# Vision state-space block with four-direction selective scan, attention and fp8 feed-forward

A Trainium2 kernel in raw Bass, and a series of changes to it. Each change is traced through the code, then its result is given.

The kernel runs in three phases, inputs, scan and outputs, and each phase gives every engine that it uses its own instruction queue, ordered against the other queues by semaphores. Every semaphore is first raised by `CREDIT`, and `done(count)` adds the same 64, so a wait for a zero or negative count passes at once. In `phase_scan` a loop goes over 32 sequences of four chunks, and each chunk holds 24 state tiles that are exponentiated by ScalarE, scanned by VectorE, weighted by VectorE and GpSimd and summed by TensorE into `py`. While chunk n is scanned, chunk n + 1 is prepared: the PSUM tensor `pp` holds in turn the `xdbl` product, the step product and the softplus sum for each half. ScalarE copies the sum to `delta`, VectorE multiplies it by `u` into `du`, and the sync queue stores both to `a.dd` and loads them back replicated into `rep`.

## The inputs

The reference program's inputs, by name, type and shape:

~~~text
x: float32 [8, 96, 64, 64]
L0_conv_ln1_w: float32 [96]
L0_conv_ln1_b: float32 [96]
L0_conv_in_proj_w: float32 [384, 96]
L0_conv_conv_w: float32 [192, 1, 3, 3]
L0_conv_conv_b: float32 [192]
L0_conv_x_proj_w: float32 [4, 38, 192]
L0_conv_dt_projs_w: float32 [4, 192, 6]
L0_conv_dt_projs_b: float32 [4, 192]
L0_conv_A_logs: float32 [4, 192, 16]
L0_conv_Ds: float32 [4, 192]
L0_conv_out_norm_w: float32 [192]
L0_conv_out_norm_b: float32 [192]
L0_conv_out_proj_w: float32 [96, 192]
L0_conv_skip_scale: float32 [96]
L0_conv_skip_scale2: float32 [96]
L0_conv_ln2_w: float32 [96]
L0_conv_ln2_b: float32 [96]
L0_conv_cab1_w: float32 [32, 96, 3, 3]
L0_conv_cab1_b: float32 [32]
L0_conv_cab2_w: float32 [96, 32, 3, 3]
L0_conv_cab2_b: float32 [96]
L0_conv_ca1_w: float32 [3, 96]
L0_conv_ca1_b: float32 [3]
L0_conv_ca2_w: float32 [96, 3]
L0_conv_ca2_b: float32 [96]
L1_attn_Wqkv: float32 [96, 288]
L1_attn_bqkv: float32 [288]
L1_attn_Wff: float32 [96, 96]
L1_attn_bff: float32 [96]
L1_ffn_W1: float32 [384, 96]
L1_ffn_b1: float32 [384]
L1_ffn_W2: float32 [96, 384]
L1_ffn_b2: float32 [96]
~~~

## The kernel

This version passes the check below. Parts that the changes do not touch are left out, as marked.

~~~python
from collections import namedtuple
from contextlib import ExitStack
import concourse.bass as bass
from concourse import mybir
ALU = mybir.AluOpType
ACT = mybir.ActivationFunctionType
F32 = mybir.dt.float32
BF16 = mybir.dt.bfloat16
F16 = mybir.dt.float16
FP8 = mybir.dt.float8e5
B, C, H, W = 8, 96, 64, 64
L = H * W
DI = 192
HALF = DI // 2
N = 16
R = 6
K = 4
WS = 8
XD = R + 2 * N
PT = 512
NT = L // PT
T = 1024
NC = L // T
J = 4
NS = DI * N // 128
PW = W + 2
HEADS = 6
FF = 4 * C
FT = FF // 128
EPS = 1e-5
CREDIT = 64
SEMAPHORES = """
# ... lines 33 to 41 left out
attended xq_made f_centered f_squared f_log f_var y1_made up_done h8_made o1_made down_done x_rstd
y_rstd t_rstd f_rstd bias_ready y_scaled xs_made o2_made y2_made passed u_loaded0 u_loaded1 skip_loaded
bc_stored bc_loaded0 bc_loaded1 bc_loaded2 bc_loaded3 dd_stored rep_loaded0 rep_loaded1 a_picked skipped
added hc_dve hc_pool
"""
def done(count):
    return count + CREDIT
def phase_inputs(nc, a):
    with ExitStack() as ctx:
        sb = lambda name, shape, dt=F32: ctx.enter_context(nc.sbuf_tensor(name, shape, dt))
        psum = lambda name, shape: ctx.enter_context(nc.psum_tensor(name, shape, F32))
        S = a.sems
# ... lines 54 to 59 left out
        X = sb("p1_x", [C, 4, PT])
        SQ, RS, XN = sb("p1_sq", [C, 2, PT]), sb("p1_rs", [C, 2, PT]), sb("p1_xn", [C, 2, PT])
        P = sb("p1_image", [C, 2, PW, PW])
        Z = sb("p1_z", [C, 2, L])
        A = sb("p1_conv", [C, 2, H, W])
        U = sb("p1_u", [C, K, L])
# ... lines 66 to 73 left out
        NW = 16 * len(loads)
        block = ctx.enter_context(nc.Block())
        @block.sync
        def _(sp):
            for dst, src in loads:
                sp.dma_start(dst[:], src[:]).then_inc(S.w1_loaded, 16)
            with sp.Fori(0, B) as b:
                for t in range(NT):
                    sp.wait_ge(S.centered, done(b * NT + t + 1 - 4))
                    sp.dma_start(X[:, t % 4, :], a.x[b, :, t * PT:(t + 1) * PT]).then_inc(x_loaded[t % 4], 16)
                sp.wait_ge(S.z_silu, done(b + 1))
                sp.dma_start(a.zs[b], Z[:, :, :]).then_inc(S.z_stored, 16)
                for h in range(2):
                    for k in (0, 2, 1, 3):
                        sp.wait_ge(u_made[k], done((b * 2 + h + 1) * (NT if k < 2 else 1)))
                        sp.dma_start(a.u[b, k, :, :, h, :].rearrange("c p t -> p c t"),
                                     U[:, k, :].rearrange("p (c t) -> p c t", c=NC)).then_inc(u_stored[k], 16)
            sp.wait_ge(S.z_stored, done(16 * B))
            for k in range(K):
                sp.wait_ge(u_stored[k], done(16 * B * 2))
        @block.tensor
        def _(pe):
            pe.wait_ge(S.w1_loaded, done(NW))
            for j in range(4):
                last = nc.tensor.matmul(po[:, 0, j:j + 1], w_in[:, j * C:(j + 1) * C], ln_b[:, :],
                                        start=True, stop=True)
            last.then_inc(S.bias1_ready, 1)
            pe.wait_ge(S.w1_scaled, done(2))
            with pe.Fori(0, B) as b:
                def centre(t):
                    n = b * NT + t
                    pe.wait_ge(x_loaded[t % 4], done((b * 2 + t // 4 + 1) * 16))
                    pe.wait_ge(S.normed, done(n - 1))
                    nc.tensor.matmul(pc[:, t % 2, :], center[:, :], X[:, t % 4, :],
                                     start=True, stop=True).then_inc(S.centered, 1)
                def variance(t):
                    n = b * NT + t
                    pe.wait_ge(S.squared, done(n + 1))
                    pe.wait_ge(S.rstd, done(n - 1))
                    nc.tensor.matmul(pv[:, t % 2, :], mean[:, :], SQ[:, t % 2, :],
                                     start=True, stop=True).then_inc(S.var, 1)
                def project(t):
                    n = b * NT + t
                    pe.wait_ge(S.normed, done(n + 1))
                    for j in range(4):
                        pe.wait_ge(S.evacuated, done((n - 1) * 4 + j + 1))
                        nc.tensor.matmul(po[:, j, :], w_in_ln[:, j * C:(j + 1) * C], XN[:, t % 2, :],
                                         start=True, stop=True).then_inc(S.projected, 1)
                centre(0)
                for t in range(NT):
                    if t + 1 < NT:
                        centre(t + 1)
                    variance(t)
                    if t > 0:
                        project(t - 1)
                project(NT - 1)
# ... lines 130 to 137 left out
                def square(t):
                    n = b * NT + t
                    act.wait_ge(S.centered, done(n + 1))
                    act.wait_ge(S.var, done(n - 1))
                    nc.scalar.activation(SQ[:, t % 2, :], pc[:, t % 2, :], ACT.Square).then_inc(S.squared, 1)
# ... lines 143 to 190 left out
        def _(dve):
            nc.vector.memset(P[:, :, :, :], 0.0).then_inc(S.p1_zeroed, 1)
            nc.vector.memset(eps[:, :], EPS).then_inc(S.p1_zeroed, 1)
            dve.wait_ge(S.w1_loaded, done(NW))
            nc.vector.tensor_scalar(w_in_ln[:, :], w_in[:, :], ln_w[:, 0:1], None,
                                    ALU.mult).then_inc(S.w1_scaled, 1)
            with dve.Fori(0, B) as b:
                def normalise(t):
                    n = b * NT + t
                    dve.wait_ge(S.rstd, done(n + 1))
                    dve.wait_ge(S.projected, done((n - 1) * 4))
                    nc.vector.tensor_tensor(XN[:, t % 2, :], pc[:, t % 2, :], RS[:, t % 2, :],
                                            ALU.mult).then_inc(S.normed, 1)
                def convolve(t):
                    top, end = max(WS * t - 1, 0), H if t == NT - 1 else WS * t + WS - 1
                    dve.wait_ge(S.evacuated, done((b * NT + t + 1) * 4))
                    if t == 0:
                        dve.wait_ge(S.u_made0, done(b * 2 * NT))
                        dve.wait_ge(S.u_made1, done(b * 2 * NT))
                    for tap in range(9):
                        for h in range(2):
                            src = P[:, h, top + tap // 3:end + tap // 3, tap % 3:tap % 3 + W]
                            if tap == 0:
                                op = nc.vector.tensor_scalar(A[:, h, top:end], src, conv_w[:, h, 0:1], None, ALU.mult)
                            else:
                                dve.wait_ge(S.convolved, done((b * NT + t) * 18 + tap * 2 + h - 1))
                                op = nc.vector.scalar_tensor_tensor(A[:, h, top:end], src, conv_w[:, h, tap:tap + 1],
                                                                    A[:, h, top:end], ALU.mult, ALU.add)
                            op.then_inc(S.convolved, 1)
                for t in range(NT):
                    normalise(t)
                    if t > 0:
                        convolve(t - 1)
                convolve(NT - 1)
                for h in range(2):
                    for k in range(2):
                        dve.wait_ge(u_made[k], done((b * 2 + h + 1) * NT))
                        dve.wait_ge(u_stored[k + 2], done((b * 2 + h) * 16))
                        nc.vector.tensor_copy(U[:, k + 2, :], U[:, k, ::-1]).then_inc(u_made[k + 2], 1)
def phase_scan(nc, a):
    with ExitStack() as ctx:
        sb = lambda name, shape, dt=F32: ctx.enter_context(nc.sbuf_tensor(name, shape, dt))
        psum = lambda name, shape: ctx.enter_context(nc.psum_tensor(name, shape, F32))
        S = a.sems
        BK = B * K
# ... lines 236 to 238 left out
        w_x, w_dt, b_dt = sb("w_x", [HALF, 2, XD]), sb("w_dt", [XD, DI]), sb("b_dt", [HALF, 2])
        w_skip = sb("w_skip", [HALF, 2, HALF])
        u = sb("u", [HALF, 2, 2, T])
        xdbl = sb("xdbl", [XD, T])
        E, LG, RL = (sb(n, [HALF, T]) for n in ("E", "LG", "RL"))
        W1 = sb("W1", [HALF + 1, T])
        delta, du = sb("delta", [HALF, T]), sb("du", [HALF, T])
        rep = sb("rep", [128, 2, 2, 3, T])
        BC = sb("BC", [128, 2, 4, T])
        dBu = sb("dBu", [128, 4, T])
        h = sb("h", [128, 2, T])
        hC = sb("hC", [128, 6, T])
        carry = sb("carry", [128, NS])
        y = sb("y", [HALF, 2, T])
        pd = psum("pd", [128, 2, T])
        py, pp = psum("py", [128, T]), psum("pp", [128, T])
        loads = [(a_neg, a.a_log), (fold, a.fold), (eye, a.eye), (neg, a.neg)]
        NW = 16 * len(loads)
        t2 = lambda t: slice(t * PT, (t + 1) * PT)
        rep_loaded = [S.rep_loaded0, S.rep_loaded1]
        bc_loaded = [S.bc_loaded0, S.bc_loaded1, S.bc_loaded2, S.bc_loaded3]
        y_stored = [S.y_stored0, S.y_stored1]
        u_loaded = [S.u_loaded0, S.u_loaded1]
        def where(i):
            half, rest = divmod(i, NS // 2)
            r, g = divmod(rest, 3)
            return half, r, g
        def carries(bk, c, i):
            return (bk * (NC - 1) + c) * NS + i + 1
        def at(bk, c, i):
            return bk * NC + c + i // NS, i % NS
        block = ctx.enter_context(nc.Block())
        def chunk_loop(eng, body):
            with eng.Fori(0, BK - 1) as bk:
                for c in range(NC):
                    body(bk, c, NC)
            for c in range(NC):
                body(BK - 1, c, NC - 1 - c)
        @block.sync
        def _(sp):
            for dst, src in loads:
                sp.dma_start(dst[:], src[:]).then_inc(S.w2_loaded, 16)
            def load_weights(bk):
                sp.wait_ge(S.pe_dt, done(bk * NC * 2))
                sp.sem_inc(S.passed, 1)
                sp.wait_ge(S.relu_made, done(bk * NC * 2))
                sp.sem_inc(S.passed, 1)
                for dst, src in ((w_x, a.w_x), (w_dt, a.w_dt), (b_dt, a.b_dt)):
                    sp.dma_start(dst[:], src[bk]).then_inc(S.wk_loaded, 16)
            def load_skip(bk):
                sp.wait_ge(S.skipped, done(bk * NC * 2))
                sp.sem_inc(S.passed, 1)
                sp.dma_start(w_skip[:], a.w_skip[bk]).then_inc(S.skip_loaded, 16)
            def load_u(m, s):
                sp.wait_ge(S.skipped, done((m - 1) * 2))
                sp.sem_inc(S.passed, 1)
                sp.wait_ge(S.du_made, done((m - 1) * 2))
                sp.sem_inc(S.passed, 1)
                sp.dma_start(u[:, s, :, :], a.u_flat[m]).then_inc(u_loaded[s], 16)
            def store_bc(m, s):
                sp.wait_ge(S.x_dbl_copied, done(m + 1))
                sp.sem_inc(S.passed, 1)
                for r in range(4):
                    sp.wait_ge(bc_loaded[r], done((m - 1) * 64))
                    sp.sem_inc(S.passed, 1)
                sp.dma_start(a.bc[s], xdbl[R:XD, :]).then_inc(S.bc_stored, 16)
            def load_bc(m, s, r):
                sp.wait_ge(S.bc_stored, done((m + 1) * 16))
                sp.sem_inc(S.passed, 1)
                sp.wait_ge(S.dbu, done((m - 1) * NS + NS // 2 + 3 * r + 3))
                sp.sem_inc(S.passed, 1)
                sp.wait_ge(S.hc_dve, done((m - 1) * 16 + 8 + 2 * r + 2))
                sp.sem_inc(S.passed, 1)
                sp.wait_ge(S.hc_pool, done((m - 1) * 8 + 4 + r + 1))
                sp.sem_inc(S.passed, 1)
                for j in range(4):
                    sp.dma_start(BC[32 * j:32 * j + 32, :, r, :],
                                 a.bc_rows[s, :, 4 * r + j, :].partition_broadcast(32)).then_inc(bc_loaded[r], 16)
            def store_prep(m, half):
                sp.wait_ge(rep_loaded[half], done(m * 64))
                sp.sem_inc(S.passed, 1)
                sp.wait_ge(S.delta_made, done(m * 2 + half + 1))
                sp.sem_inc(S.passed, 1)
                sp.dma_start(a.dd[half, 0], delta[:, :]).then_inc(S.dd_stored, 16)
                sp.wait_ge(S.du_made, done(m * 2 + half + 1))
                sp.sem_inc(S.passed, 1)
                sp.dma_start(a.dd[half, 1], du[:, :]).then_inc(S.dd_stored, 16)
            def load_rep(m, half):
                sp.wait_ge(S.dd_stored, done((m * 2 + half + 1) * 32))
                sp.sem_inc(S.passed, 1)
                sp.wait_ge(S.exped, done((m - 1) * NS + (half + 1) * NS // 2))
                sp.sem_inc(S.passed, 1)
                sp.wait_ge(S.dbu, done((m - 1) * NS + (half + 1) * NS // 2))
                sp.sem_inc(S.passed, 1)
                for j in range(4):
                    sp.dma_start(rep[32 * j:32 * j + 32, half, :, :, :].rearrange("d x g t -> d (x g) t"),
                                 a.dd[half].rearrange("x (g d) t -> d (x g) t", g=3)).then_inc(rep_loaded[half], 16)
            def store_y(n, half):
                sp.wait_ge(S.y_made, done(n * 2 + half + 1))
                sp.sem_inc(S.passed, 1)
                sp.dma_start(a.y_flat[n, :, half, :], y[:, half, :]).then_inc(y_stored[half], 16)
            load_weights(0)
            load_skip(0)
            load_u(0, 0)
            load_u(1, 1)
            store_bc(0, 0)
            for r in range(3):
                load_bc(0, 0, r)
            store_prep(0, 0)
            load_rep(0, 0)
            def body(bk, c, left):
                n, s = bk * NC + c, c % 2
                store_prep(n, 1)
                load_rep(n, 1)
                load_bc(n, s, 3)
                if left:
                    store_bc(n + 1, 1 - s)
                if c > 0:
                    store_y(n - 1, 1)
                if left:
                    store_prep(n + 1, 0)
                    load_rep(n + 1, 0)
                store_y(n, 0)
                if left:
                    if left >= 2:
                        load_u(n + 2, s)
                    if c == NC - 1:
                        load_skip(bk + 1)
                    for r in range(3):
                        load_bc(n + 1, 1 - s, r)
                if c == NC - 2 and left == NC:
                    load_weights(bk + 1)
                if c == NC - 1:
                    store_y(n, 1)
            chunk_loop(sp, body)
            for half in range(2):
                sp.wait_ge(y_stored[half], done(16 * BK * NC))
        @block.tensor
        def _(pe):
            mm = nc.tensor.matmul
            def make_x_dbl(m, s):
                pe.wait_ge(u_loaded[s], done((m - s + 2) * 8))
                pe.wait_ge(S.wk_loaded, done((m // NC + 1) * 48))
                pe.wait_ge(S.delta_made, done(m * 2))
                pe.wait_ge(S.du_made, done(m * 2))
                for t in range(2):
                    for half in range(2):
                        last = mm(pp[0:XD, t2(t)], w_x[:, half, :], u[:, s, half, t2(t)],
                                  start=(half == 0), stop=(half == 1))
                last.then_inc(S.pe_x, 1)
            def make_step(m, half):
                if half == 0:
                    pe.wait_ge(S.x_dbl_copied, done(m + 1))
                else:
                    pe.wait_ge(S.delta_made, done(m * 2 + 1))
                    pe.wait_ge(S.du_made, done(m * 2 + 1))
                for t in range(2):
                    last = mm(pp[0:HALF, t2(t)], w_dt[:, half * HALF:(half + 1) * HALF], xdbl[:, t2(t)],
                              start=True, stop=True)
                last.then_inc(S.pe_dt, 1)
            def add_up(m, half):
                pe.wait_ge(S.relu_made, done(m * 2 + half + 1))
                pe.wait_ge(S.w_made, done(m * 2 + half + 1))
                for t in range(2):
                    mm(pp[0:HALF, t2(t)], neg[:, :], W1[:, t2(t)], start=True, stop=False)
                    mm(pp[0:HALF, t2(t)], eye[:, :], E[:, t2(t)], start=False, stop=False)
                    if t == 0:
                        pe.wait_ge(S.ln_made, done(m * 2 + half + 1))
                    mm(pp[0:HALF, t2(t)], eye[:, :], LG[:, t2(t)], start=False, stop=False)
                    last = mm(pp[0:HALF, t2(t)], eye[:, :], RL[:, t2(t)], start=False, stop=True)
                last.then_inc(S.added, 1)
            def skip(n, s, half):
                if half == 0:
                    pe.wait_ge(S.skip_loaded, done((n // NC + 1) * 16))
                for t in range(2):
                    last = mm(py[0:HALF, t2(t)], w_skip[:, half, :], u[:, s, half, t2(t)],
                              start=False, stop=False, skip_group_check=True)
                last.then_inc(S.skipped, 1)
            def reduce_states(n, j):
                if j % 4 == 0:
                    pe.wait_ge(S.y_made, done(n * 2 + j // 4))
                pe.wait_ge(S.hc_dve, done((n * 8 + j) * 2 + 2))
                pe.wait_ge(S.hc_pool, done(n * 8 + j + 1))
                for t in range(2):
                    for g in range(3):
                        last = mm(py[32 * g:32 * g + 32, t2(t)], fold[:, :], hC[:, j % 2 * 3 + g, t2(t)],
                                  start=(j % 4 == 0), stop=(j % 4 == 3), skip_group_check=True)
                last.then_inc(S.reduced, 1)
            pe.wait_ge(S.w2_loaded, done(NW))
            pe.wait_ge(S.w2_cast, done(1))
            make_x_dbl(0, 0)
            make_step(0, 0)
            add_up(0, 0)
            make_step(0, 1)
            add_up(0, 1)
            def body(bk, c, left):
                n, s = bk * NC + c, c % 2
                for j in range(8):
                    if left and j == 0:
                        make_x_dbl(n + 1, 1 - s)
                    if left and j == 1:
                        make_step(n + 1, 0)
                    if left and j == 4:
                        make_step(n + 1, 1)
                    reduce_states(n, j)
                    if j % 4 == 1:
                        skip(n, s, j // 4)
                    if left and j == 2:
                        add_up(n + 1, 0)
                    if left and j == 6:
                        add_up(n + 1, 1)
            chunk_loop(pe, body)
        @block.scalar
        def _(act):
            go = nc.scalar.activation
            def pick_a(bk):
                act.wait_ge(S.exped, done(bk * NC * NS))
                act.sem_inc(S.passed, 1)
                go(a_now[:, :], a_neg[:, bk % K, :], ACT.Identity).then_inc(S.a_picked, 1)
                act.wait_ge(S.a_picked, done(bk + 1))
            def expo(n, i):
                half, r, g = where(i)
                if r == 0 and g == 0:
                    act.wait_ge(rep_loaded[half], done((n + 1) * 64))
                if (g + 1) % 3 == 2:
                    act.wait_ge(S.scanned, done(n * NS + i - 1))
                else:
                    act.wait_ge(S.hc_dve, done((n * 8 + i // 3) * 2 + (1 if g == 2 else 0)))
                go(pd[:, i % 2, :], rep[:, half, 0, g, :], ACT.Exp,
                   scale=a_now[:, i:i + 1]).then_inc(S.exped, 1)
            def save_state(bk, c, i):
                half, r, g = where(i)
                n = bk * NC + c
                if g == 2:
                    act.wait_ge(S.scanned, done(n * NS + i + 1))
                    src = h[:, i // 3 % 2, T - 1:T]
                else:
                    act.wait_ge(S.hc_dve, done((n * 8 + i // 3) * 2 + g + 1))
                    src = pd[:, i % 2, T - 1:T]
                go(carry[:, i:i + 1], src, ACT.Identity).then_inc(S.carried, 1)
                if g < 2:
                    act.wait_ge(S.carried, done(carries(bk, c, i)))
            def copy_x_dbl(m):
                act.wait_ge(S.pe_x, done(m + 1))
                act.wait_ge(S.bc_stored, done(m * 16))
                act.wait_ge(S.pe_dt, done(m * 2))
                go(xdbl[:, :], pp[0:XD, :], ACT.Identity).then_inc(S.x_dbl_copied, 1)
            def absolute(m, half):
                act.wait_ge(S.pe_dt, done(m * 2 + half + 1))
                act.wait_ge(S.added, done(m * 2 + half))
                go(E[:, :], pp[0:HALF, :], ACT.Abs, bias=b_dt[:, half:half + 1]).then_inc(S.abs_made, 1)
            def exp_abs(m, half):
                act.wait_ge(S.abs_made, done(m * 2 + half + 1))
                go(E[:, :], E[:, :], ACT.Exp, scale=-1.0).then_inc(S.e_made, 1)
            def relu(m, half):
                go(RL[:, :], pp[0:HALF, :], ACT.Relu, bias=b_dt[:, half:half + 1]).then_inc(S.relu_made, 1)
            def one_plus(m, half):
                act.wait_ge(S.e_made, done(m * 2 + half + 1))
                go(W1[0:HALF, :], E[:, :], ACT.Identity, bias=1.0).then_inc(S.w_made, 1)
            def log(m, half):
                act.wait_ge(S.w_made, done(m * 2 + half + 1))
                go(LG[:, :], W1[0:HALF, :], ACT.Ln).then_inc(S.ln_made, 1)
            def copy_delta(m, half):
                act.wait_ge(S.added, done(m * 2 + half + 1))
                act.wait_ge(S.dd_stored, done((m * 2 + half) * 32))
                go(delta[:, :], pp[0:HALF, :], ACT.Identity).then_inc(S.delta_made, 1)
            def copy_y(n, half):
                act.wait_ge(S.reduced, done(n * 8 + half * 4 + 4))
                act.wait_ge(y_stored[half], done(n * 16))
                go(y[:, half, :], py[0:HALF, :], ACT.Identity).then_inc(S.y_made, 1)
            nc.scalar.preload_act_table_set("natural_log_exp_and_others")
            act.wait_ge(S.w2_loaded, done(NW))
            go(a_neg[:, :, :], a_neg[:, :, :], ACT.Exp).then_inc(S.a_exp, 1)
            copy_x_dbl(0)
            for half in range(2):
                for step in (absolute, exp_abs, relu, one_plus, log, copy_delta):
                    if half == 0 or step is not copy_delta:
                        step(0, half)
            act.wait_ge(S.a_ready, done(1))
            pick_a(0)
            for i in range(2):
                expo(0, i)
            AT = {2: [(copy_x_dbl,)], 4: [(absolute, 0)], 5: [(exp_abs, 0)], 6: [(relu, 0)], 7: [(one_plus, 0)],
                  8: [(log, 0)], 10: [(copy_delta, 0)], 14: [(absolute, 1)], 16: [(exp_abs, 1)], 17: [(relu, 1)],
                  18: [(one_plus, 1)], 19: [(log, 1)]}
            def body(bk, c, left):
                n = bk * NC + c
                for i in range(NS):
                    if c < NC - 1:
                        save_state(bk, c, i)
                    if left or i + 2 < NS:
                        if c == NC - 1 and i + 2 == NS:
                            pick_a(bk + 1)
                        expo(*at(bk, c, i + 2))
                    if i == 0:
                        copy_delta(n, 1)
                    if i == 3 and c > 0:
                        copy_y(n - 1, 1)
                    if i == 15:
                        copy_y(n, 0)
                    if left:
                        for step, *which in AT.get(i, ()):
                            step(n + 1, *which)
                if c == NC - 1:
                    copy_y(n, 1)
            chunk_loop(act, body)
        @block.vector
        def _(dve):
            v = nc.vector
            def delta_u(m, s, half):
                if half == 0:
                    dve.wait_ge(u_loaded[s], done((m - s + 2) * 8))
                dve.wait_ge(S.delta_made, done(m * 2 + half + 1))
                dve.wait_ge(S.dd_stored, done((m * 2 + half) * 32))
                v.tensor_tensor(du[:, :], pp[0:HALF, :], u[:, s, half, :], ALU.mult).then_inc(S.du_made, 1)
            def scan(bk, c, i):
                half, r, g = where(i)
                n = bk * NC + c
                dve.wait_ge(S.exped, done(n * NS + i + 1))
                dve.wait_ge(S.dbu, done(n * NS + i + 1))
                if c > 0:
                    dve.wait_ge(S.carried, done(carries(bk, c - 1, i)))
                if g == 2:
                    dve.wait_ge(S.hc_pool, done(n * 8 + i // 3 - 1))
                    if i >= 6 and c < NC - 1:
                        dve.wait_ge(S.carried, done(carries(bk, c, i - 6)))
                    dst = h[:, i // 3 % 2, :]
                else:
                    dst = pd[:, i % 2, :]
                v.tensor_tensor_scan(dst, pd[:, i % 2, :], dBu[:, i % 4, :], carry[:, i:i + 1] if c else 0.0,
                                     ALU.mult, ALU.add).then_inc(S.scanned, 1)
            def weigh(n, i):
                half, r, g = where(i)
                dve.wait_ge(S.scanned, done(n * NS + i + 1))
                dve.wait_ge(bc_loaded[r], done((n + 1) * 64))
                dve.wait_ge(S.reduced, done(n * 8 + i // 3 - 1))
                v.tensor_tensor(hC[:, i % 6, :], pd[:, i % 2, :], BC[:, 1, r, :], ALU.mult).then_inc(S.hc_dve, 1)
            v.memset(W1[HALF:HALF + 1, :], 1.0).then_inc(S.w2_cast, 1)
            dve.wait_ge(S.a_exp, done(1))
            v.tensor_scalar(a_neg[:, :, :], a_neg[:, :, :], -1.0, None, ALU.mult).then_inc(S.a_ready, 1)
            delta_u(0, 0, 0)
            def body(bk, c, left):
                n, s = bk * NC + c, c % 2
                for i in range(NS):
                    scan(bk, c, i)
                    if where(i)[2] < 2:
                        weigh(n, i)
                    if i == 0:
                        delta_u(n, s, 1)
                    if i == 12 and left:
                        delta_u(n + 1, 1 - s, 0)
            chunk_loop(dve, body)
        @block.gpsimd
        def _(pool):
            def drive(n, i):
                half, r, g = where(i)
                if r == 0 and g == 0:
                    pool.wait_ge(rep_loaded[half], done((n + 1) * 64))
                if g == 0 and half == 0:
                    pool.wait_ge(bc_loaded[r], done((n + 1) * 64))
                pool.wait_ge(S.scanned, done(n * NS + i - 3))
                nc.gpsimd.tensor_tensor(dBu[:, i % 4, :], rep[:, half, 1, g, :], BC[:, 0, r, :],
                                        ALU.mult).then_inc(S.dbu, 1)
            def weigh(n, i):
                half, r, g = where(i)
                pool.wait_ge(S.scanned, done(n * NS + i + 1))
                pool.wait_ge(S.reduced, done(n * 8 + i // 3 - 1))
                nc.gpsimd.tensor_tensor(hC[:, i % 6, :], h[:, i // 3 % 2, :], BC[:, 1, r, :],
                                        ALU.mult).then_inc(S.hc_pool, 1)
            for i in range(3):
                drive(0, i)
            def body(bk, c, left):
                n = bk * NC + c
                for j in range(8):
                    if not (not left and j == 7):
                        for i in range(3 * j + 3, 3 * j + 6):
                            drive(*at(bk, c, i))
                    weigh(n, 3 * j + 2)
            chunk_loop(pool, body)
def phase_outputs(nc, a):
    with ExitStack() as ctx:
        sb = lambda name, shape, dt=F32: ctx.enter_context(nc.sbuf_tensor("p3_" + name, shape, dt))
        S = a.sems
        center, mean = sb("center", [C, C]), sb("mean", [C, C])
        center2, mean2 = sb("center2", [HALF, 2, HALF]), sb("mean2", [HALF, HALF])
        head_mask, ident = sb("head_mask", [C, C]), sb("ident", [C + 1, C + 1])
        w_out, norm_w, norm_b = sb("w_out", [HALF, 2, C]), sb("norm_w", [HALF, 2]), sb("norm_b", [HALF, 2])
        skip1, skip2, ln_w, ln_b = (sb(n, [C, 1]) for n in ("skip1", "skip2", "ln_w", "ln_b"))
        cab1, cab1_b = sb("cab1", [C, 9, C // 3]), sb("cab1_b", [128, 1])
        cab2, cab2_b = sb("cab2", [C, 3, C]), sb("cab2_b", [C, 1])
        ca1, ca1_b, ca2, ca2_b = sb("ca1", [C, 3]), sb("ca1_b", [3, 1]), sb("ca2", [3, C]), sb("ca2_b", [C, 1])
        w_q, w_k, w_v = sb("w_q", [C, C + 1]), sb("w_k", [C + 1, C]), sb("w_v", [C + 1, C])
        w_ff, b_ff = sb("w_ff", [C, C]), sb("b_ff", [C + 1, C])
        b1_f, b2_f = sb("b1_f", [128, FT]), sb("b2_f", [C, 1])
        w1, w2, b1_8, b2_8 = (sb(n, s, FP8) for n, s in (("w1", [C, FF]), ("w2", [128, FT, C]), ("b1_8", [128, FT]),
                                                         ("b2_8", [C, 1])))
        eps = sb("eps", [C, 1])
        y_all = sb("y", [128, 3, L])
        Y = y_all[0:HALF, :, :]
        w1_f = y_all[0:C, 0, 0:FF]
        w2_f = y_all[:, 1, 0:FF * C // 128].rearrange("p (j c) -> p j c", c=C)
        ACC = sb("acc", [C + 1, 2, L])
        X = sb("x", [C, L])
        XL = sb("xl", [C, PW, PW])
        G3 = sb("g3", [C, PW, W])
        HC = sb("hc_image", [C, L])
        Z = sb("z", [HALF, 2, 2, PT])
        SQ, RS, YN = sb("sq", [HALF, 2, 2 * PT]), sb("rs", [HALF, 2, PT]), sb("yn", [HALF, 2, 2, PT])
        SQ1, RS1, XN = sb("sq1", [C, 2, PT]), sb("rs1", [C, 2, PT]), sb("xn", [C, 2, PT])
        pooled, hidden, att = sb("pooled", [C, NT]), sb("hidden", [3, 1]), sb("att", [C, 1])
        tok = sb("tok", [128, 2, 4 * (C + 1)])
        gram, gk, kv, kvf, proj = (sb(n, [C + 1, C + 1]) for n in ("gram", "gk", "kv", "kvf", "proj"))
        XQ, Y1, H8 = sb("xq", [C, 2, PT], FP8), sb("y1", [128, FT, PT], F16), sb("h8", [128, FT, PT], FP8)
        O1 = sb("o1", [C, PT], F16)
        ps = ctx.enter_context(nc.psum_tensor("p3_ps", [128, 8, PT], F32))
        loads = [(center, a.center), (mean, a.mean), (center2, a.center2), (mean2, a.mean2), (head_mask, a.head_mask),
                 (ident, a.ident), (w_out, a.w_out), (norm_w, a.norm_w), (norm_b, a.norm_b), (skip1, a.skip1),
                 (skip2, a.skip2), (ln_w, a.ln2_w), (ln_b, a.ln2_b), (cab1, a.cab1), (cab1_b, a.cab1_b),
                 (cab2, a.cab2), (cab2_b, a.cab2_b), (ca1, a.ca1), (ca1_b, a.ca1_b), (ca2, a.ca2), (ca2_b, a.ca2_b),
                 (w_q, a.w_q), (w_k, a.w_k), (w_v, a.w_v), (w_ff, a.w_ff), (b_ff, a.b_ff), (w1_f, a.w1),
                 (w2_f, a.w2), (b1_f, a.b1), (b2_f, a.b2)]
        NW = 16 * len(loads)
# ... lines 661 to 664 left out
        def _(sp):
            for dst, src in loads:
                sp.dma_start(dst if dst is w1_f or dst is w2_f else dst[:], src[:]).then_inc(S.w3_loaded, 16)
            sp.wait_ge(S.w3_ready, done(9))
            def load_y(b, h, k, slot, sem):
                sp.dma_start(Y[:, slot, :].rearrange("p (c t) -> p c t", c=NC),
                             a.y[b, k, :, :, h, :].rearrange("c p t -> p c t")).then_inc(sem, 16)
            with sp.Fori(0, B) as b:
                for h in range(2):
                    n = b * 2 + h
                    sp.wait_ge(S.acc_made, done(n))
                    load_y(b, h, 0, 0, S.y_loaded0)
                    sp.wait_ge(S.y_sum13, done(n))
                    load_y(b, h, 2, 2, S.y_loaded2)
                    load_y(b, h, 1, 1, S.y_loaded1)
                    sp.wait_ge(S.y_sum02, done(n + 1))
                    load_y(b, h, 3, 2, S.y_loaded3)
                    if h == 0:
                        sp.wait_ge(S.out_stored, done(b * NT * 16))
                        sp.dma_start(X[:, :], a.x[b]).then_inc(S.x3_loaded, 16)
                for t in range(NT):
                    n = b * NT + t
                    sp.wait_ge(S.gated, done(n - 1))
                    sp.dma_start(Z[:, t % 2, :, :], a.zs[b, :, :, tile(t)]).then_inc(z_loaded[t % 2], 16)
                for t in range(NT):
                    sp.wait_ge(S.out_made, done(b * NT + t + 1))
                    sp.dma_start(a.out[b, :, tile(t)], X[:, tile(t)]).then_inc(S.out_stored, 16)
            sp.wait_ge(S.out_stored, done(16 * B * NT))
        @block.tensor
        def _(pe):
# ... lines 695 to 697 left out
            with pe.Fori(0, B) as b:
# ... lines 699 to 730 left out
                def var_x(t):
                    n = b * NT + t
                    pe.wait_ge(S.x_squared, done(n + 1))
                    pe.wait_ge(S.x_log, done(n))
                    mm(ps[0:C, 7, :], mean[:, :], SQ1[:, t % 2, :], start=True, stop=True).then_inc(S.x_var, 1)
# ... lines 736 to 790 left out
                def add_gram(t):
                    pe.wait_ge(S.t_copied, done(b * NT + t + 1))
                    for j in range(4):
                        tj = tok[:, t % 2, j * (C + 1):(j + 1) * (C + 1)]
                        last = mm(ps[0:C + 1, 6, 0:C + 1], tj, tj, start=(t == 0 and j == 0),
                                  stop=(t == NT - 1 and j == 3))
                    last.then_inc(S.gram_added, 1)
                for i in range(NT + 2):
# ... lines 799 to 817 left out
                def attend(t):
                    n = b * NT + t
                    pe.wait_ge(S.t2_made, done(n))
                    mm(ps[0:C, 0, :], proj[:, 0:C], ACC[:, 0, tile(t)], start=True, stop=True) \
                        .then_inc(S.attended, 1)
# ... lines 823 to 828 left out
                def var_f(t):
                    n = b * NT + t
                    pe.wait_ge(S.f_squared, done(n + 1))
                    pe.wait_ge(S.f_log, done(n))
                    mm(ps[0:C, 2, :], mean[:, :], SQ1[:, t % 2, :], start=True, stop=True).then_inc(S.f_var, 1)
                def up(t):
                    n = b * NT + t
                    pe.wait_ge(S.xq_made, done(n + 1))
                    pe.wait_ge(S.y1_made, done(n))
                    pe.sem_inc(S.passed, 1)
                    for j in range(FT):
                        last = mm(ps[:, 3 + j, :], w1[:, j * 128:(j + 1) * 128], XQ[:, t % 2, :], start=True, stop=True)
                    last.then_inc(S.up_done, 1)
                def down(t):
                    n = b * NT + t
                    pe.wait_ge(S.h8_made, done(n + 1))
                    pe.wait_ge(S.o1_made, done(n))
                    pe.sem_inc(S.passed, 1)
                    for j in range(FT):
                        last = mm(ps[0:C, 6, :], w2[:, j, :], H8[:, j, :], start=(j == 0), stop=(j == FT - 1))
# ... lines 849 to 861 left out
        def _(act):
            act.wait_ge(S.w3_loaded, done(NW))
            act.wait_ge(S.w3_ready, done(9))
            go = nc.scalar.activation
            def rstd(n, bank, dst, width, log, ready):
                go(dst, ps[0:width, bank, :], ACT.Ln, bias=eps[0:width, :]).then_inc(log, 1)
                act.wait_ge(log, done(n + 1))
                go(dst, dst, ACT.Exp, scale=-0.5).then_inc(ready, 1)
            with act.Fori(0, B) as b:
# ... lines 871 to 956 left out
        def _(dve):
# ... lines 958 to 971 left out
            with dve.Fori(0, B) as b:
# ... lines 973 to 1026 left out
                for i in range(NT + 2):
# ... lines 1028 to 1038 left out
                    if 1 <= i <= NT:
# ... lines 1040 to 1044 left out
                        dve.wait_ge(S.down_done, done(n - 1))
                        dve.sem_inc(S.passed, 1)
                        v.tensor_scalar(H8[:, :, :], Y1[:, :, :], 0.0, None, ALU.max, saturate=False) \
                            .then_inc(S.h8_made, 1)
                    if i < NT:
                        dve.wait_ge(S.f_rstd, done(n + 1))
                        dve.wait_ge(S.up_done, done(n - 1))
                        dve.sem_inc(S.passed, 1)
                        v.tensor_tensor(XQ[:, i % 2, :], ps[0:C, 1, :], RS1[:, i % 2, :], ALU.mult, saturate=False) \
                            .then_inc(S.xq_made, 1)
        @block.gpsimd
        def _(pool):
            with pool.Fori(0, B) as b:
                for h in range(2):
                    n = b * 2 + h
                    pool.wait_ge(S.y_loaded1, done((n + 1) * 16))
                    pool.wait_ge(S.y_loaded3, done((n + 1) * 16))
                    nc.gpsimd.tensor_tensor(Y[:, 1, :], Y[:, 1, :], Y[:, 2, ::-1], ALU.add) \
                        .then_inc(S.y_sum13, 1)
                for t in range(NT):
                    n = b * NT + t
                    pool.wait_ge(S.y_scaled, done(n * 2 + 2))
                    pool.wait_ge(z_loaded[t % 2], done((b * 4 + t // 2 + 1) * 16))
                    nc.gpsimd.tensor_tensor(YN[:, t % 2], YN[:, t % 2], Z[:, t % 2], ALU.mult) \
                        .then_inc(S.gated, 1)
def program(nc, a):
    names = SEMAPHORES.split()
    with ExitStack() as ctx:
        a.sems = namedtuple("Sems", names)(*[ctx.enter_context(nc.semaphore(n)) for n in names])
        with nc.Block() as block:
            @block.gpsimd
            def _(pool):
                for s in a.sems:
                    pool.sem_inc(s, CREDIT)
        phase_inputs(nc, a)
        phase_scan(nc, a)
        phase_outputs(nc, a)
class Args:
    pass
def kernel(**inputs):
# ... lines 1085 to 1096 left out
    arrays = dict(
# ... lines 1098 to 1103 left out
        w_skip=f(np.tile(w_skip, (B, 1, 1, 1))),
        w_x=f(np.tile(i["x_proj_w"].reshape(K, XD, 2, HALF).transpose(0, 3, 2, 1), (B, 1, 1, 1))),
        w_dt=f(np.tile(np.pad(i["dt_projs_w"].transpose(0, 2, 1), ((0, 0), (0, XD - R), (0, 0))), (B, 1, 1))),
        b_dt=f(np.tile(i["dt_projs_b"].reshape(K, 2, HALF).transpose(0, 2, 1), (B, 1, 1))),
# ... lines 1108 to 1113 left out
    arrays |= dict(
# ... lines 1115 to 1120 left out
        cab1=f(i["cab1_w"].transpose(1, 2, 3, 0).reshape(C, 9, C // 3)), cab1_b=f(np.tile(i["cab1_b"], 4)[:, None]),
# ... lines 1122 to 1129 left out
    for name, v in arrays.items():
        a.__dict__[name] = nc.dram_tensor("in_" + name, v.shape, mybir.dt.from_np(v.dtype), kind="ExternalInput").ap()
    a.u = nc.dram_tensor("u_dram", (B, K, NC, HALF, 2, T), F32).ap()
    a.y = nc.dram_tensor("y_dram", (B, K, NC, HALF, 2, T), F32).ap()
    a.zs = nc.dram_tensor("zs_dram", (B, HALF, 2, L), F32).ap()
    a.dd = nc.dram_tensor("dd_dram", (2, 2, HALF, T), F32).ap()
    a.bc = nc.dram_tensor("bc_dram", (2, 2 * N, T), F32).ap()
# ... lines 1137 to 1139 left out
    a.out = nc.dram_tensor("out", (B, C, L), F32, kind="ExternalOutput").ap()
# ... lines 1141 to 1144 left out
~~~

## The check

Each version is built for the chip and then run in the instruction-level simulator with its race detector on. The run must end, and the outputs must be finite and agree with the reference within bounds. A version can fail by a data race (a PSUM bank conflict among them), a semaphore race, a deadlock, NaN or inf, wrong values, a read of memory that it has not written, or a refusal by the build. The simulator fills memory that was never written with NaN and refuses most reads of bytes that still belong to an earlier tile.

## Change 1, to the kernel above

~~~diff
--- before.py
+++ after.py
@@ -518,9 +518,9 @@
             pick_a(0)
             for i in range(2):
                 expo(0, i)
-            AT = {2: [(copy_x_dbl,)], 4: [(absolute, 0)], 5: [(exp_abs, 0)], 6: [(relu, 0)], 7: [(one_plus, 0)],
-                  8: [(log, 0)], 10: [(copy_delta, 0)], 14: [(absolute, 1)], 16: [(exp_abs, 1)], 17: [(relu, 1)],
-                  18: [(one_plus, 1)], 19: [(log, 1)]}
+            AT = {1: [(copy_x_dbl,)], 3: [(absolute, 0)], 4: [(exp_abs, 0)], 5: [(relu, 0)], 6: [(one_plus, 0)],
+                  7: [(log, 0)], 10: [(copy_delta, 0)], 13: [(absolute, 1)], 15: [(exp_abs, 1)], 16: [(relu, 1)],
+                  17: [(one_plus, 1)], 18: [(log, 1)], 21: [(copy_delta, 1)]}
             def body(bk, c, left):
                 n = bk * NC + c
                 for i in range(NS):
~~~

This change moves most `AT` entries one iteration earlier and adds `(copy_delta, 1)` at iteration 21. Two things are to be checked: whether `delta_made` rises exactly once for each chunk and half, as its waiters count it, and whether each moved step waits only for `pe_x`, `pe_dt` or `added` counts that the tensor queue can reach without a later scalar step.

The new entry `21: [(copy_delta, 1)]` runs `copy_delta(1, 1)` in chunk 0, and the kept line `copy_delta(n, 1)` under `if i == 0:` runs it again in chunk 1. `delta_made` is 3 after `copy_delta(1, 0)`, 4 after the first of the two and 5 after the second. One half is counted twice.

The moved steps wait on tensor work whose scalar inputs come earlier. `copy_x_dbl` at 1 needs `make_x_dbl` at `j == 0`, and `copy_delta(1, 1)` at 21 needs `add_up` at `j == 6`, fed by `log` at 18. None of them waits on a later scalar step.

In chunk 1 the vector queue runs `scan` and `weigh` of state 0, then `delta_u(1, 1, 1)`, which needs `delta_made` 4 and `dd_stored` 96, both independent of the second copy. ScalarE passes `save_state` on `hc_dve` 17, that `weigh`, then issues the second copy, which needs `added` 4 and `dd_stored` 96. Both read `pp[0:HALF, :]`, unordered, and the Trainium skill's PSUM page makes two engines' reads of one bank and quadrant a collision. The second write of `delta` can also hit its store, but that same instruction reads `pp` first.

Verdict: it fails with a data race.

Result: the version failed with a data race.

~~~text
PsumBankConflict: PSUM bank conflict (core 0): Activation READ(pp) and the earlier DVE READ(pp) both use PSUM bank 6, partitions 0-31, and nothing orders them: the earlier instruction is DVE instruction #1299 and engine Activation is only synchronized with DVE instructions through #1298. Two engines may not access one 2048-byte PSUM bank within the same 32-partition quadrant at the same time, reads included and whether or not their bytes overlap (here partitions 0-95 on DVE and 0-95 on Activation): the bank is one single-ported RAM per partition and the hardware does not arbitrate. On trn2 the NEFF runs to completion and NRT reports TRAINIUM_NC_ERROR_TYPE_PSUM_COLLISION (NRT_EXEC_COMPLETED_WITH_ERR, code 1004), a colliding read can return corrupted data and a colliding Activation or DVE write is mostly dropped; measured for every pairing of a PE write, an Activation read or write and a DVE read or write in one block, clean across quadrants and across banks. Order the two with a semaphore wait, or put them on different banks. (neuron-cc's scheduler fences such pairs, in a pass concourse does not run; Tile serializes the accesses to each PSUM bank.)
[cut]
~~~

## Change 2, to the kernel above

~~~diff
--- before.py
+++ after.py
@@ -346,9 +346,9 @@
                 load_bc(0, 0, r)
             store_prep(0, 0)
             load_rep(0, 0)
+            store_prep(0, 1)
             def body(bk, c, left):
                 n, s = bk * NC + c, c % 2
-                store_prep(n, 1)
                 load_rep(n, 1)
                 load_bc(n, s, 3)
                 if left:
@@ -358,16 +358,18 @@
                 if left:
                     store_prep(n + 1, 0)
                     load_rep(n + 1, 0)
+                    load_bc(n + 1, 1 - s, 0)
                 store_y(n, 0)
                 if left:
+                    load_bc(n + 1, 1 - s, 1)
                     if left >= 2:
                         load_u(n + 2, s)
+                    if c == NC - 2 and left == NC:
+                        load_weights(bk + 1)
+                    load_bc(n + 1, 1 - s, 2)
                     if c == NC - 1:
                         load_skip(bk + 1)
-                    for r in range(3):
-                        load_bc(n + 1, 1 - s, r)
-                if c == NC - 2 and left == NC:
-                    load_weights(bk + 1)
+                    store_prep(n + 1, 1)
                 if c == NC - 1:
                     store_y(n, 1)
             chunk_loop(sp, body)
@@ -431,22 +433,23 @@
             add_up(0, 0)
             make_step(0, 1)
             add_up(0, 1)
+            make_x_dbl(1, 1)
             def body(bk, c, left):
                 n, s = bk * NC + c, c % 2
                 for j in range(8):
                     if left and j == 0:
-                        make_x_dbl(n + 1, 1 - s)
-                    if left and j == 1:
                         make_step(n + 1, 0)
-                    if left and j == 4:
-                        make_step(n + 1, 1)
-                    reduce_states(n, j)
-                    if j % 4 == 1:
-                        skip(n, s, j // 4)
                     if left and j == 2:
                         add_up(n + 1, 0)
                     if left and j == 6:
                         add_up(n + 1, 1)
+                    if left >= 2 and j == 7:
+                        make_x_dbl(n + 2, s)
+                    reduce_states(n, j)
+                    if j % 4 == 1:
+                        skip(n, s, j // 4)
+                    if left and j == 3:
+                        make_step(n + 1, 1)
             chunk_loop(pe, body)
         @block.scalar
         def _(act):
@@ -512,8 +515,7 @@
             copy_x_dbl(0)
             for half in range(2):
                 for step in (absolute, exp_abs, relu, one_plus, log, copy_delta):
-                    if half == 0 or step is not copy_delta:
-                        step(0, half)
+                    step(0, half)
             act.wait_ge(S.a_ready, done(1))
             pick_a(0)
             for i in range(2):
@@ -530,11 +532,9 @@
                         if c == NC - 1 and i + 2 == NS:
                             pick_a(bk + 1)
                         expo(*at(bk, c, i + 2))
-                    if i == 0:
-                        copy_delta(n, 1)
-                    if i == 3 and c > 0:
+                    if i == 2 and c > 0:
                         copy_y(n - 1, 1)
-                    if i == 15:
+                    if i == 14:
                         copy_y(n, 0)
                     if left:
                         for step, *which in AT.get(i, ()):
@@ -577,16 +577,17 @@
             dve.wait_ge(S.a_exp, done(1))
             v.tensor_scalar(a_neg[:, :, :], a_neg[:, :, :], -1.0, None, ALU.mult).then_inc(S.a_ready, 1)
             delta_u(0, 0, 0)
+            delta_u(0, 0, 1)
             def body(bk, c, left):
                 n, s = bk * NC + c, c % 2
                 for i in range(NS):
                     scan(bk, c, i)
                     if where(i)[2] < 2:
                         weigh(n, i)
-                    if i == 0:
-                        delta_u(n, s, 1)
-                    if i == 12 and left:
+                    if i == 11 and left:
                         delta_u(n + 1, 1 - s, 0)
+                    if i == 22 and left:
+                        delta_u(n + 1, 1 - s, 1)
             chunk_loop(dve, body)
         @block.gpsimd
         def _(pool):
~~~

This change moves `store_prep`, `make_x_dbl`, the second-half `delta_u` and several loads earlier, and issues the second-half `copy_delta` before the loop instead of inside `body`. Two things are to be checked: whether `make_x_dbl(n + 2, s)` overwrites `pp` only after its last readers, and whether `copy_delta` runs for both halves of every chunk, so that `delta_made` reaches each awaited count.

`make_x_dbl(n + 2, s)` waits for `delta_made` and `du_made` at `m * 2`, which is 4 for n = 0. The last readers of `pp` before it are `copy_delta` and `delta_u` for the second half of chunk 1, and those are what would raise the two counts to 4. The overwrite is therefore held until they have read.

The prologue's `step(0, half)` brings `delta_made` to 2. The body's `copy_delta(n, 1)` is deleted, and `AT` lists `copy_delta` only in `10: [(copy_delta, 0)]`, so chunk 0 raises the count to 3 and no further.

In chunk 0 VectorE runs `scan` and `weigh` for state 22, then `delta_u(n + 1, 1 - s, 1)`, which needs `delta_made` 4. `scanned` stays at 23. ScalarE reaches `i` 23, where `save_state` with `g == 2` needs `scanned` 24. Its next `copy_delta` is entry 10 of chunk 1, behind that wait. VectorE waits for a count only ScalarE raises, and ScalarE for one only VectorE raises. The tensor and sync queues stop on the same missing `delta_made`, and the loop never leaves chunk 0.

Verdict: it deadlocks.

Result: the version deadlocked.

~~~text
DeadlockException: Deadlock detected!
simulate(): machine quiescent with 6 timeline(s) still parked — deadlock:
  Core 0: DVE waits for ACT, ACT waits for DVE.
  The program has branches, so an instruction said to be still to come may never run.
  Core 0: DVE is stuck at I-10864 (FusedRegOps, just before kernel.py:553): delta_made (Sem146) is 67 and must be >= 68. ACT I-4381 (Activation, kernel.py:507) adds 1 on each pass of its loop, and ACT is stuck in that loop at I-4533; 6 more instructions would add to it.
  Core 0: ACT is stuck at I-4533 (Activation, kernel.py:481): scanned (Sem140) is 87 and must be >= 88. DVE I-5901 (TensorScalarPtr, kernel.py:568) adds 1 on each pass of its loop, and DVE is stuck in that loop at I-10864; 191 more instructions would add to it.
[cut]
~~~

## Change 3, to the kernel above

~~~diff
--- before.py
+++ after.py
@@ -530,11 +530,9 @@
                         if c == NC - 1 and i + 2 == NS:
                             pick_a(bk + 1)
                         expo(*at(bk, c, i + 2))
-                    if i == 0:
-                        copy_delta(n, 1)
-                    if i == 3 and c > 0:
+                    if i == 2 and c > 0:
                         copy_y(n - 1, 1)
-                    if i == 15:
+                    if i == 14:
                         copy_y(n, 0)
                     if left:
                         for step, *which in AT.get(i, ()):
~~~

This change drops the `copy_delta(n, 1)` call at iteration 0 of the scalar `body` and issues both in-loop `copy_y` calls one iteration earlier. Two things are to be checked: whether the `reduced` counts awaited by `copy_y` can be reached without a later scalar step, and whether `delta_made` reaches the counts that `store_prep`, `delta_u` and `make_x_dbl` await.

`copy_y(n, 0)` at `i == 14` waits for `reduced` at n * 8 + 4, the work of `reduce_states(n, 3)`. That needs states up to 11, whose `expo` calls are issued by `i` 9, and the `add_up(n + 1, 0)` before it needs scalar steps only up to `i` 8. `copy_y(n - 1, 1)` at `i == 2` needs states of the chunk before. The earlier positions put no later scalar step in front of these counts.

The prologue skips `copy_delta(0, 1)` through `if half == 0 or step is not copy_delta:`, so `delta_made` is 1 when the loop starts. With `copy_delta(n, 1)` gone, the next raise is entry 10 of `AT`.

VectorE runs `scan` and `weigh` for state 0, making `hc_dve` 1, and then `delta_u(n, s, 1)` waits for `delta_made` 2. ScalarE passes `i` 0 on `hc_dve` 1, and at `i` 1 `save_state` waits for `hc_dve` 2, the `weigh` of state 1. That `weigh` stands behind `delta_u`, and `delta_u` needs a `copy_delta` that stands behind `save_state`. The circle is closed in chunk 0, and `make_x_dbl(1, 1)` and `store_prep(0, 1)` are held by the same count.

Verdict: it deadlocks.

Result: the version deadlocked.

~~~text
DeadlockException: Deadlock detected!
simulate(): machine quiescent with 7 timeline(s) still parked — deadlock:
  Core 0: DVE waits for ACT, ACT waits for DVE.
  The program has branches, so an instruction said to be still to come may never run.
  Core 0: DVE is stuck at I-10850 (FusedRegOps, just before kernel.py:551): delta_made (Sem146) is 65 and must be >= 66. ACT I-4368 (Activation, kernel.py:504) would add 1, but comes 56 instructions after I-4225, where ACT is stuck; 6 more instructions would add to it.
  Core 0: ACT is stuck at I-4225 (Activation, kernel.py:478): hc_dve (Sem232) is 65 and must be >= 66. DVE I-5899 (TensorTensor, kernel.py:573) adds 1 on each pass of its loop, and DVE is stuck in that loop at I-10850; 127 more instructions would add to it.
[cut]
~~~

## Change 4, to the kernel above

This one passes the check and is taken as given; a later change starts from it.

~~~diff
--- before.py
+++ after.py
@@ -346,9 +346,9 @@
                 load_bc(0, 0, r)
             store_prep(0, 0)
             load_rep(0, 0)
+            store_prep(0, 1)
             def body(bk, c, left):
                 n, s = bk * NC + c, c % 2
-                store_prep(n, 1)
                 load_rep(n, 1)
                 load_bc(n, s, 3)
                 if left:
@@ -358,16 +358,18 @@
                 if left:
                     store_prep(n + 1, 0)
                     load_rep(n + 1, 0)
+                    load_bc(n + 1, 1 - s, 0)
                 store_y(n, 0)
                 if left:
+                    load_bc(n + 1, 1 - s, 1)
                     if left >= 2:
                         load_u(n + 2, s)
+                    if c == NC - 2 and left == NC:
+                        load_weights(bk + 1)
+                    load_bc(n + 1, 1 - s, 2)
                     if c == NC - 1:
                         load_skip(bk + 1)
-                    for r in range(3):
-                        load_bc(n + 1, 1 - s, r)
-                if c == NC - 2 and left == NC:
-                    load_weights(bk + 1)
+                    store_prep(n + 1, 1)
                 if c == NC - 1:
                     store_y(n, 1)
             chunk_loop(sp, body)
@@ -431,22 +433,23 @@
             add_up(0, 0)
             make_step(0, 1)
             add_up(0, 1)
+            make_x_dbl(1, 1)
             def body(bk, c, left):
                 n, s = bk * NC + c, c % 2
                 for j in range(8):
                     if left and j == 0:
-                        make_x_dbl(n + 1, 1 - s)
-                    if left and j == 1:
                         make_step(n + 1, 0)
-                    if left and j == 4:
-                        make_step(n + 1, 1)
-                    reduce_states(n, j)
-                    if j % 4 == 1:
-                        skip(n, s, j // 4)
                     if left and j == 2:
                         add_up(n + 1, 0)
                     if left and j == 6:
                         add_up(n + 1, 1)
+                    if left >= 2 and j == 7:
+                        make_x_dbl(n + 2, s)
+                    reduce_states(n, j)
+                    if j % 4 == 1:
+                        skip(n, s, j // 4)
+                    if left and j == 3:
+                        make_step(n + 1, 1)
             chunk_loop(pe, body)
         @block.scalar
         def _(act):
@@ -512,15 +515,14 @@
             copy_x_dbl(0)
             for half in range(2):
                 for step in (absolute, exp_abs, relu, one_plus, log, copy_delta):
-                    if half == 0 or step is not copy_delta:
-                        step(0, half)
+                    step(0, half)
             act.wait_ge(S.a_ready, done(1))
             pick_a(0)
             for i in range(2):
                 expo(0, i)
-            AT = {2: [(copy_x_dbl,)], 4: [(absolute, 0)], 5: [(exp_abs, 0)], 6: [(relu, 0)], 7: [(one_plus, 0)],
-                  8: [(log, 0)], 10: [(copy_delta, 0)], 14: [(absolute, 1)], 16: [(exp_abs, 1)], 17: [(relu, 1)],
-                  18: [(one_plus, 1)], 19: [(log, 1)]}
+            AT = {1: [(copy_x_dbl,)], 3: [(absolute, 0)], 4: [(exp_abs, 0)], 5: [(relu, 0)], 6: [(one_plus, 0)],
+                  7: [(log, 0)], 10: [(copy_delta, 0)], 13: [(absolute, 1)], 15: [(exp_abs, 1)], 16: [(relu, 1)],
+                  17: [(one_plus, 1)], 18: [(log, 1)], 21: [(copy_delta, 1)]}
             def body(bk, c, left):
                 n = bk * NC + c
                 for i in range(NS):
@@ -530,11 +532,9 @@
                         if c == NC - 1 and i + 2 == NS:
                             pick_a(bk + 1)
                         expo(*at(bk, c, i + 2))
-                    if i == 0:
-                        copy_delta(n, 1)
-                    if i == 3 and c > 0:
+                    if i == 2 and c > 0:
                         copy_y(n - 1, 1)
-                    if i == 15:
+                    if i == 14:
                         copy_y(n, 0)
                     if left:
                         for step, *which in AT.get(i, ()):
@@ -577,16 +577,17 @@
             dve.wait_ge(S.a_exp, done(1))
             v.tensor_scalar(a_neg[:, :, :], a_neg[:, :, :], -1.0, None, ALU.mult).then_inc(S.a_ready, 1)
             delta_u(0, 0, 0)
+            delta_u(0, 0, 1)
             def body(bk, c, left):
                 n, s = bk * NC + c, c % 2
                 for i in range(NS):
                     scan(bk, c, i)
                     if where(i)[2] < 2:
                         weigh(n, i)
-                    if i == 0:
-                        delta_u(n, s, 1)
-                    if i == 12 and left:
+                    if i == 11 and left:
                         delta_u(n + 1, 1 - s, 0)
+                    if i == 22 and left:
+                        delta_u(n + 1, 1 - s, 1)
             chunk_loop(dve, body)
         @block.gpsimd
         def _(pool):
~~~

## Change 5, on top of change 4

~~~diff
--- before.py
+++ after.py
@@ -346,9 +346,9 @@
                 load_bc(0, 0, r)
             store_prep(0, 0)
             load_rep(0, 0)
-            store_prep(0, 1)
             def body(bk, c, left):
                 n, s = bk * NC + c, c % 2
+                store_prep(n, 1)
                 load_rep(n, 1)
                 load_bc(n, s, 3)
                 if left:
~~~

This change removes `store_prep(0, 1)` from before the loop and puts `store_prep(n, 1)` at the head of the sync `body`. Two things are to be checked: whether `dd_stored` rises by 32 exactly once per chunk and half, as its waiters count it, and whether no write to `a.dd[1]` can overlap a `load_rep` that reads it.

The sync body now starts with `store_prep(n, 1)` and still issues `store_prep(n + 1, 1)` near its end. Chunk 0's second half is stored once, at the head of body 0. Chunk 1's is stored at the end of body 0, taking `dd_stored` from 96 to 128, and again at the head of body 1, taking it to 160. One half raises the count by 64.

A store to `a.dd[1]` waits for `rep_loaded[1]` at `m * 64`. For the repeated store m is 1, so 64 is met by `load_rep(0, 1)`. `load_rep(1, 1)` follows and needs `dd_stored` 128, which the first pair alone reaches, so it can read `a.dd[1]` while the repeat writes. That fault comes after the repeat has been issued.

The repeat itself is met first. Its waits are `rep_loaded[1]` 64 and `delta_made` 4, both already met by the first store, and the sync queue's last `dd_stored` wait was 96, in `load_rep(1, 0)`. The Trainium skill's DMA page says two DMAs on one queue are not ordered in their writes, so two writes of `a.dd[1, 0]` are in flight with nothing between them.

Verdict: it fails with a data race.

Result: the version failed with a data race.

~~~text
RaceCondition: Single-core race (core 0)
WRITE(dd_dram) without proper synchronization with prior op WRITE(dd_dram) that updates dd_stored to 176, but this WRITE only waited on dd_stored >= 160. Both are SDMA packets (numbered per (queue, engine) ring, over the whole run, in the order their producers registered them): prior is packets on HWDGE queue of SP (qSPDynamicHW) engines 0,1,2,3,4,5,6,7,8,9,10,11,12,13,14,15 (#203 on engine 0); current is packets on HWDGE queue of SP (qSPDynamicHW) engines 0,1,2,3,4,5,6,7,8,9,10,11,12,13,14,15 (#205 on engine 0): same ring (engine 0), but no packet from #203 up to (not including) #205 carries  [cut]
[cut]
~~~

## Change 6, to the kernel above

~~~diff
--- before.py
+++ after.py
@@ -512,8 +512,7 @@
             copy_x_dbl(0)
             for half in range(2):
                 for step in (absolute, exp_abs, relu, one_plus, log, copy_delta):
-                    if half == 0 or step is not copy_delta:
-                        step(0, half)
+                    step(0, half)
             act.wait_ge(S.a_ready, done(1))
             pick_a(0)
             for i in range(2):
~~~

This change makes the scalar prologue run `copy_delta(0, 1)` along with the other preparation steps of chunk 0. Two things are to be checked: whether the `added` and `dd_stored` counts that this call awaits can be reached before the loop starts, and whether `delta_made` rises exactly once for each chunk and half, as `store_prep`, `delta_u` and the tensor queue count it.

The added call `copy_delta(0, 1)` waits for `added` 2 and `dd_stored` 32. `add_up(0, 1)` in the tensor prologue waits for scalar prologue steps that stand before this call, and it follows `make_step(0, 1)`, which waits for `delta_u(0, 0, 0)`. `store_prep(0, 0)` before the sync loop gives the 32. Both counts are reached before the loop.

The body still has `copy_delta(n, 1)` under `if i == 0:`. So `delta_made` is 2 after the prologue and 3 after body 0 copies the same half again, one more than the waiters count.

In body 0 VectorE runs `scan` and `weigh` of state 0, then `delta_u(0, 0, 1)`, whose waits, `delta_made` 2 and `dd_stored` 32, the prologue already satisfies. ScalarE passes `save_state` on `hc_dve` 1, which is that `weigh`, and issues the second copy on `added` 2 and `dd_stored` 32. Nothing orders it against `delta_u`, and both read all of `pp[0:HALF, :]`, the same banks and quadrants. Two engines reading one bank collide even when neither writes. The repeat's write of `delta` can also hit its store, but that instruction reads `pp` first.

Verdict: it fails with a data race.

Result: the version failed with a data race.

~~~text
PsumBankConflict: PSUM bank conflict (core 0): Activation READ(pp) and the earlier DVE READ(pp) both use PSUM bank 6, partitions 0-31, and nothing orders them: the earlier instruction is DVE instruction #1257 and engine Activation is only synchronized with DVE instructions through #1256. Two engines may not access one 2048-byte PSUM bank within the same 32-partition quadrant at the same time, reads included and whether or not their bytes overlap (here partitions 0-95 on DVE and 0-95 on Activation): the bank is one single-ported RAM per partition and the hardware does not arbitrate. On trn2 the NEFF runs to completion and NRT reports TRAINIUM_NC_ERROR_TYPE_PSUM_COLLISION (NRT_EXEC_COMPLETED_WITH_ERR, code 1004), a colliding read can return corrupted data and a colliding Activation or DVE write is mostly dropped; measured for every pairing of a PE write, an Activation read or write and a DVE read or write in one block, clean across quadrants and across banks. Order the two with a semaphore wait, or put them on different banks. (neuron-cc's scheduler fences such pairs, in a pass concourse does not run; Tile serializes the accesses to each PSUM bank.)
[cut]
~~~
